# A change to a kernel

A Trainium2 kernel in raw Bass. Each change is traced through the code before it is run; then its result is given, and at the end why.

## The inputs

From the reference program:

~~~python
kernel_name = 'mk_lm_tower_d1_tok_ids512_r4_3dceb4'
~~~

The reference program's inputs, by name, type and shape:

~~~text
x: int32 [8, 512]
mask_BS_i1_0: int32 [8, 512]
itok_BS_0_999: int32 [8, 512]
itok_BS_0_63: int32 [8, 512]
mask_BS_i0_1: int32 [8, 512]
mask_BS_b0_1: bool [8, 512]
L0_tok_emb: float32 [128, 192]
L0_tok_Wq: float32 [2, 192, 192]
L0_tok_bq: float32 [2, 192]
L0_tok_Wk: float32 [2, 192, 192]
L0_tok_bk: float32 [2, 192]
L0_tok_Wv: float32 [2, 192, 192]
L0_tok_bv: float32 [2, 192]
L0_tok_Wo: float32 [2, 192, 192]
L0_tok_bo: float32 [2, 192]
L0_tok_W1: float32 [2, 768, 192]
L0_tok_b1: float32 [2, 768]
L0_tok_W2: float32 [2, 192, 768]
L0_tok_b2: float32 [2, 192]
L0_tok_g1: float32 [2, 192]
L0_tok_beta1: float32 [2, 192]
L0_tok_g2: float32 [2, 192]
L0_tok_beta2: float32 [2, 192]
L0_tok_gf: float32 [192]
L0_tok_betaf: float32 [192]
L0_tok_Wc: float32 [128, 192]
L0_tok_bc: float32 [128]
L0_attn_ind: float32 [128, 128]
L0_attn_a1_in_w: float32 [384, 128]
L0_attn_a1_in_b: float32 [384]
L0_attn_a1_out_w: float32 [128, 128]
L0_attn_a1_out_b: float32 [128]
L0_attn_a1_ln1_g: float32 [128]
L0_attn_a1_ln1_b: float32 [128]
L0_attn_a1_ln2_g: float32 [128]
L0_attn_a1_ln2_b: float32 [128]
L0_attn_a1_l1_w: float32 [512, 128]
L0_attn_a1_l1_b: float32 [512]
L0_attn_a1_l2_w: float32 [128, 512]
L0_attn_a1_l2_b: float32 [128]
L0_attn_a2_in_w: float32 [384, 128]
L0_attn_a2_in_b: float32 [384]
L0_attn_a2_out_w: float32 [128, 128]
L0_attn_a2_out_b: float32 [128]
L0_attn_a2_ln1_g: float32 [128]
L0_attn_a2_ln1_b: float32 [128]
L0_attn_a2_ln2_g: float32 [128]
L0_attn_a2_ln2_b: float32 [128]
L0_attn_a2_l1_w: float32 [512, 128]
L0_attn_a2_l1_b: float32 [512]
L0_attn_a2_l2_w: float32 [128, 512]
L0_attn_a2_l2_b: float32 [128]
L0_ffn_ln_g: float32 [128]
L0_ffn_ln_b: float32 [128]
L0_ffn_wg_group: float32 [128, 4]
L0_ffn_wg_inner: float32 [4, 128, 8]
L0_ffn_W1: float32 [4, 8, 128, 512]
L0_ffn_b1: float32 [4, 8, 512]
L0_ffn_W2: float32 [4, 8, 512, 128]
L0_ffn_b2: float32 [4, 8, 128]
L0_ffn_gln_g: float32 [4, 128]
L0_ffn_gln_b: float32 [4, 128]
~~~

## The kernel

This version passes the check below. Parts that the changes do not touch are left out, as marked.

~~~python
from contextlib import ExitStack
import numpy as np
import concourse.bass as bass
from concourse import mybir
F32, F32R, BF16 = mybir.dt.float32, mybir.dt.float32r, mybir.dt.bfloat16
I32, U8 = mybir.dt.int32, mybir.dt.uint8
ALU, ACT, AX = mybir.AluOpType, mybir.ActivationFunctionType, mybir.AxisListType
P = 128
B, S = 8, 512
NT = S // P
NB = 2
VOCAB = 128
D, H, DH = 192, 12, 16
KT = 2
DP = D // KT
LAYERS, FF = 2, 768
FC = FF // P
E = 128
IH = E // DH
IF = 512 // P
G, X, XH = 4, 8, 512
XC = XH // P
# ... lines 23 to 28 stand in the diff
        self.nc, self.name, self.ctx, self.outer, self.sems = nc, name, ctx, outer, {}
        self.sem_ctx = ctx if rounds else outer
        self.done, self.go, self.seen = (self.lasting(x) for x in ("round_done", "round_go", "round_seen"))
    def sb(self, name, shape, dt=F32):
        return self.ctx.enter_context(self.nc.sbuf_tensor(f"{self.name}_{name}", shape, dt))
    def psum(self, name):
        return self.ctx.enter_context(self.nc.psum_tensor(f"{self.name}_{name}", [P, 512], F32))
    def lasting(self, name):
        return self.outer.enter_context(self.nc.semaphore(f"{self.name}_{name}"))
    def sem(self, name):
        self.sems[name] = self.sem_ctx.enter_context(self.nc.semaphore(f"{self.name}_{name}"))
        return self.sems[name]
    def wait_lasting(self, eng, sem, value):
        eng.wait_ge(sem, value)
        eng.sem_inc(self.seen, 1)
    def end_round(self, eng, i):
        eng.drain().then_inc(self.done, 1)
        eng.wait_ge(self.go, i + 1)
        eng.sem_inc(self.seen, 1)
    def zero_round(self, pool, i):
        pool.drain().then_inc(self.done, 1)
        pool.wait_ge(self.done, i * 5 + 5)
        pool.sem_inc(self.seen, 1)
        for s in self.sems.values():
            pool.sem_clear(s)
        pool.sem_inc(self.go, 1)
class Chain:
    def __init__(self, eng, sem):
        self.eng, self.sem, self.n = eng, sem, 0
    def mark(self, ins):
        self.n += 1
        ins.then_inc(self.sem, 1)
        return self.n
    def after(self, n=None):
        self.eng.wait_ge(self.sem, self.n if n is None else n)
# ... lines 64 to 77 left out
    def take(self, eng, key):
        n = self.number[key]
        eng.wait_ge(self.full[n % self.ring], n // self.ring + 1)
        return self.banks[n % self.ring]
    def copied(self, ins, key):
        ins.then_inc(self.free[self.number[key] % self.ring], 1)
    def wait_copied(self, eng, key):
        n = self.number[key]
        eng.wait_ge(self.free[n % self.ring], n // self.ring + 1)
def embed(nc, a, outer):
    with ExitStack() as ctx:
        ph = Phase(nc, "embed", ctx, outer, rounds=False)
# ... lines 90 to 96 left out
        kb = ph.sb("kb", [B, 2, S + 2])
        banks = [ph.psum(f"bank{b}") for b in range(RING)]
        loaded, pad_in, stored = ph.sem("loaded"), ph.sem("pad_in"), ph.sem("stored")
        casted, hot, biased = ph.sem("casted"), ph.sem("hot"), ph.sem("biased")
        tiles = Tiles(ph, banks, [t for t in range(N // P // 2)])
        block = ctx.enter_context(nc.Block())
        @block.sync
        def _(sp):
            sp.dma_start(emb[:, :], a["emb"]).then_inc(loaded, 16)
            sp.dma_start(vocab[:, :], a["iota"]).then_inc(loaded, 16)
# ... lines 107 to 118 stand in the diff
            for c in range(8):
# ... lines 120 to 124 left out
            dve.wait_ge(pad_in, 16)
# ... lines 126 to 131 left out
            dve.tensor_scalar(kb[:, 1, 0:S], padf[:, :], -10000.0, None, ALU.mult).then_inc(biased, 1)
# ... lines 133 to 149 left out
def tower(nc, a, outer):
    with ExitStack() as ctx:
        ph = Phase(nc, "tower", ctx, outer)
# ... lines 153 to 159 stand in the diff
        mask = ph.sb("mask", [P, 2, P], BF16)
        onerow = ph.sb("onerow", [1, P], F32R)
        onesr = ph.sb("onesr", [1, S])
# ... lines 163 to 165 left out
        half = ph.sb("half", [P, NT])
        x = [ph.sb(f"x{s}", [P, NT, D]) for s in range(NB)]
        xb = [ph.sb(f"xb{s}", [P, NT, D]) for s in range(NB)]
        xT = [ph.sb(f"xT{s}", [DP, KT, S]) for s in range(NB)]
        qk = ph.sb("qk", [DP, 4, KT, S], F32R)
        q_st = [ph.sb(f"q_st{s}", [P, H // 2, S], F32R) for s in range(NB)]
        k_st = [ph.sb(f"k_st{s}", [P, H // 2, S + 2], F32R) for s in range(NB)]
# ... lines 173 to 175 left out
        padrow = ph.sb("padrow", [1, NB, S], F32R)
# ... lines 177 to 187 left out
        ogm = ph.sb("ogm", [H, D])
        st6, mv = ph.sb("st6", [P, NB, NT, 6]), ph.sb("mv", [P, NB, NT, 2])
# ... lines 190 to 196 stand in the diff
        QUERY_TILES = (1, 0, 2, 3)
# ... lines 198 to 224 left out
                    order.append(("rows", s, row_tile(k)))
# ... lines 226 to 235 left out
        tiles = Tiles(ph, banks, order)
        o_full, o_free = ph.sem("o_full"), ph.sem("o_free")
        o_clear = ph.lasting("o_clear")
# ... lines 239 to 245 stand in the diff
        xb_ready, xb2_ready = ph.sem("xb_ready"), ph.sem("xb2_ready")
# ... lines 247 to 249 left out
        normed, moments, roots = ph.sem("normed"), ph.sem("moments"), ph.sem("roots")
        dve_chain, pool_chain = ph.sem("dve_chain"), ph.sem("pool_chain")
# ... lines 252 to 257 stand in the diff
        def stack(buf, h):
            return buf[64 * (h % 2):64 * (h % 2) + 3 * DH + 1, h // 2, :]
        @block.sync
        def _(sp):
            for dst, src in ((ident, "ident"), (identb, "identb"), (heads, "heads"), (headrow, "headrow")):
                sp.dma_start(dst[:], a[src]).then_inc(consts_in, 16)
            sp.dma_start(mask[:, :, :], a["mask"]).then_inc(consts_in, 16)
            sp.wait_ge(consts_set, 1)
            for s in range(NB):
                for par in range(2):
# ... lines 268 to 315 stand in the diff
            pool.memset(half[:, :], -0.5).then_inc(consts_set, 1)
            pool.memset(ones12[:, :], 1.0).then_inc(consts_set, 1)
            pool.memset(onerow[:, :].bitcast(F32), 1.0).then_inc(consts_set, 1)
# ... lines 319 to 335 stand in the diff
                        if s:
                            tiles.take(pool, ("sg", s - 1))
                        for w in range(2):
                            for m in range(KT):
# ... lines 340 to 345 stand in the diff
                        for par in range(2):
                            for j in range(2):
                                if s + par + j:
                                    pool.wait_ge(kglob, 4 * s + 2 * par + j)
                                pool.tensor_copy(
                                    k_st[s][64 * par:64 * par + 3 * DH, :, S + j:S + j + 1],
                                    k_st[s][64 * par:64 * par + 3 * DH, :, 0:1].bitcast(F32)).then_inc(kglob, 1)
                    for s in range(NB):
                        for i in range(NT):
# ... lines 355 to 358 left out
                            if n:
                                tiles.wait_copied(pool, ("rows", (n - 1) // NT, (n - 1) % NT))
# ... lines 361 to 398 stand in the diff
                for t in range(n):
                    mm = pe.transpose(bank[0:DP, t * P:t * P + P], tile_of(src, t), ident[:, :])
                tiles.filled(mm, key)
# ... lines 402 to 410 left out
            with pe.Fori(0, LAYERS) as layer:
# ... lines 412 to 421 stand in the diff
                        for w in range(2):
                            for m in range(KT):
                                key = ("qk", s, w, m)
# ... lines 425 to 435 left out
                                       v[s][0:1, 0, :, :].rearrange("p h w -> p (h w)"), start=True, stop=True)
# ... lines 437 to 443 stand in the diff
                                pe.matmul(bank[:, :], qg[:, w, m, :], qk[:, kw, m, :], start=(n == 0), stop=False)
                                n += 1
                        mm = pe.matmul(bank[:, :], onerow[:, :], padrow[:, s, :], start=False, stop=True)
                        tiles.filled(mm, ("sg", s))
# ... lines 448 to 454 stand in the diff
                                bl = blocks(i)
# ... lines 456 to 514 left out
                                key = ("rows", s, row_tile(k))
# ... lines 516 to 526 left out
                    for s in range(NB):
                        for k in range(KT):
                            tiles.wait_copied(pe, ("oT", s, k))
# ... lines 530 to 536 stand in the diff
                        for k in range(KT):
# ... lines 538 to 545 left out
                    for s in range(NB):
                        for c in range(FC):
                            tiles.wait_copied(pe, ("up", s, c))
# ... lines 549 to 554 stand in the diff
                with act.Fori(0, ROUNDS) as r:
                    ph.wait_lasting(act, weights_in, NW * (layer + 1))
                    ph.wait_lasting(act, wq_scaled, layer + 1)
                    for s in range(NB):
                        bank = tiles.take(act, ("xT", s, 0))
                        tiles.copied(act.activation(xT[s][:, 0, :], bank[0:DP, :], ACT.Copy), ("xT", s, 0))
                    for s in range(NB):
                        for w in range(2):
                            for m in range(KT):
                                bank = tiles.take(act, ("qk", s, w, m))
                                if s:
                                    act.wait_ge(qk_out, 64 * s)
# ... lines 567 to 595 left out
                                    tiles.take(act, ("rows", (n - 2) // NT, (n - 2) % NT))
# ... lines 597 to 606 left out
                    for s in range(NB):
                        for c in range(0, FC, 2):
                            bank = tiles.take(act, ("up", s, c))
# ... lines 610 to 619 stand in the diff
                dve.tensor_scalar(cols[:, 0, :], cols[:, 0, :], DH ** -0.5, None, ALU.mult).then_inc(wq_scaled, 1)
                with dve.Fori(0, ROUNDS) as r:
                    ph.wait_lasting(dve, wq_scaled, layer + 1)
                    ch = Chain(dve, dve_chain)
# ... lines 624 to 629 stand in the diff
                                dve.wait_ge(split_hi, s * 4 + w * KT + m + 1)
                                key = ("qk", s, w, m)
                                bank = tiles.take(dve, key)
# ... lines 633 to 638 stand in the diff
                                v[s][:, 2 * t:2 * t + 2, :, 0:DH],
                                bank[:, 0:2 * D].rearrange("p (t h d) -> p t h d", t=2, d=DH),
# ... lines 641 to 653 left out
                    for s in range(NB):
                        def gather(i):
                            n = s * NT + i
                            dve.wait_ge(glob_ready, n + 1)
                            bank = tiles.take(dve, ("rows", s, i))
                            tiles.copied(dve.tensor_tensor(
                                osum[:, :, :], bank[:, 0:H * 32].rearrange("p (h w) -> p h w", w=32)[:, :, 0:W17],
                                glob[:, :, :], ALU.add), ("rows", s, i))
# ... lines 662 to 668 stand in the diff
                                .then_inc(o_tok, 1)
                        for k in range(STEPS + LAG_V + LAG_R + 1):
# ... lines 671 to 687 left out
                            if LAG_T <= k < STEPS + LAG_T and (k - LAG_T) % 2 == 0:
                                kt = k - LAG_T
                                bank = tiles.take(dve, ("pT", s, kt))
                                w_ = len(blocks(step(kt)[1])) * P
# ... lines 692 to 698 stand in the diff
                                dve.wait_ge(base_sem, s + 1)
                                tiles.take(dve, (("oT", "x1T")[ln], s, KT - 1))
                                if ln:
                                    dve.wait_ge(xb2_ready, s + 1)
                            tiles.copied(dve.tensor_tensor(
                                x[s][:, 2 * t:2 * t + 2, :].rearrange("p t d -> p (t d)"), bank[:, 0:2 * D],
# ... lines 705 to 731 stand in the diff
                                                       cols[:, 3, 1:2], ALU.mult, ALU.add), ("x1T", s, 1))
                    for s in range(NB):
                        for c in range(1, FC, 2):
                            bank = tiles.take(dve, ("up", s, c))
# ... lines 736 to 745 stand in the diff
        wc = ph.sb("wc", [DP, KT, E])
        fcols = ph.sb("fcols", [DP, 2, KT])
# ... lines 748 to 758 left out
        half = ph.sb("half", [P, NT])
# ... lines 760 to 763 left out
        def two(name, shape, dt=F32):
            return [ph.sb(f"{name}{s}", shape, dt) for s in range(NB)]
        x, xT = two("x", [P, NT, D]), two("xT", [DP, KT, S])
# ... lines 767 to 788 left out
        st6, mv = ph.sb("st6", [P, NB, NT, 6]), ph.sb("mv", [P, NB, NT, 2])
        rstd = ph.sb("rstd", [P, NB, NT])
# ... lines 791 to 794 left out
        seqs = range(NB)
# ... lines 796 to 814 left out
        tiles = Tiles(ph, banks, order)
        LNS = {(n, s): i * NB + s for i, n in enumerate(
            ("final", "x2", "x3", "y1", "h1", "y2", "x5", "z")) for s in seqs}
        ROWS = {"y1": 1, "h1": 1}
# ... lines 819 to 825 stand in the diff
        o1_full, o1_free, o2_full, o2_free = (ph.sem(n) for n in ("o1_full", "o1_free", "o2_full", "o2_free"))
        o_clear = ph.lasting("o_clear")
        moments, roots, normed = ph.sem("moments"), ph.sem("roots"), ph.sem("normed")
# ... lines 829 to 831 left out
        dve_chain, pool_chain = ph.sem("dve_chain"), ph.sem("pool_chain")
        stored = ph.sem("stored")
        block = ctx.enter_context(nc.Block())
        ROUNDS = B // NB
        BQ, BK, LG1, LB1, LG2, LB2 = range(6)
        BV, BOUT, BL2 = range(3)
# ... lines 838 to 841 left out
        def stack(buf, head):
            return buf[64 * (head % 2):64 * (head % 2) + 3 * DH, head // 2, :]
        def restack(sp, buf, src_of, sem):
            for row in range(3):
                src = src_of(row).rearrange("(c par d) q -> par d c q", par=2, d=DH)
                for par in range(2):
                    p = 64 * par + DH * row
                    sp.dma_start(buf[p:p + DH, :, :].bitcast(F32), src[par]).then_inc(sem, 16)
        @block.sync
        def _(sp):
            for dst, src in loads:
                sp.dma_start(dst[:], a[src]).then_inc(weights_in, 16)
            sp.wait_ge(points, 10)
            for w in range(2):
# ... lines 856 to 866 stand in the diff
# ... lines 867 to 877 left out
                for s in seqs:
                    sp.wait_ge(base_ready, s + 1)
                    sp.dma_start(seq(a["base"], s).rearrange("o p t d -> (o p) t d"), base[s][:, :, :])\
                        .then_inc(stored, 16)
                    sp.wait_ge(z_ready, s + 1)
                    sp.dma_start(seq(a["z"], s).rearrange("o p t d -> (o p) t d"), z[s][:, :, :])\
                        .then_inc(stored, 16)
                for s in seqs:
                    tiles.wait_copied(sp, ("zT", s))
                    sp.dma_start(seq(a["zT"], s).rearrange("o p q -> (o p) q"), hid2[s][:, 1, :])\
                        .then_inc(stored, 16)
                for s in seqs:
                    sp.wait_ge(gates_set, s + 1)
                    sp.dma_start(seq(a["gates"], s).rearrange("o p t d -> (o p) t d"), gates[s][:, :, :])\
                        .then_inc(stored, 16)
                for s in seqs:
                    tiles.wait_copied(sp, ("giT", s))
# ... lines 895 to 900 stand in the diff
            for s in seqs:
                pool.memset(v1[s][:, :, :, DH:W17], 1.0).then_inc(consts_set, 1)
                pool.memset(v2[s][:, :, DH:W17], 1.0).then_inc(consts_set, 1)
            pool.wait_ge(consts_set, 1 + 2 * NB)
            pool.wait_ge(points, 2)
            pool.tensor_scalar(rstd[:, 0, 0:1], mv[:, 0, 0:1, 1], EPS, None, ALU.add).then_inc(points, 1)
            pool.wait_ge(points, 3)
            pool.tensor_tensor(rstd[:, 0, 0:1], rstd[:, 0, 0:1], half[:, 0:1], ALU.pow).then_inc(points, 1)
            with pool.Fori(0, ROUNDS) as r:
                ch = Chain(pool, pool_chain)
                def root(name):
                    n = ROWS.get(name, NT)
                    for s in seqs:
                        pool.wait_ge(moments, LNS[name, s] + 1)
                        ch.mark(pool.tensor_scalar(rstd[:, s, 0:n], mv[:, s, 0:n, 1], EPS, None, ALU.add))
                        ch.after()
                        pool.tensor_tensor(rstd[:, s, 0:n], rstd[:, s, 0:n], half[:, 0:n], ALU.pow)\
                            .then_inc(roots, 1)
# ... lines 919 to 983 left out
                        bank = tiles.claim(pe, ("xT", s, k))
                        for t in range(NT):
                            mm = pe.transpose(bank[0:DP, t * P:t * P + P], x[s][:, t, k * DP:k * DP + DP], ident[:, :])
                        tiles.filled(mm, ("xT", s, k))
                for s in seqs:
                    for k in range(KT):
                        tiles.wait_copied(pe, ("xT", s, k))
# ... lines 991 to 1170 left out
                    bank = tiles.take(act, ("xT", s, 0))
# ... lines 1172 to 1258 left out
        def _(dve):
# ... lines 1260 to 1276 left out
            with dve.Fori(0, ROUNDS) as r:
# ... lines 1278 to 1280 left out
                def layernorm(name, src, dst):
                    n = ROWS.get(name, NT)
                    for s in seqs:
                        for t in range(n):
                            ins = dve.bn_stats(st6[:, s, t, :], src[s][:, t, :])
                        ch.mark(ins)
                        ch.after()
                        for t in range(n):
                            ins = dve.bn_aggr(mv[:, s, t, :], st6[:, s, t, :])
                        ins.then_inc(moments, 1)
                    for s in seqs:
                        dve.wait_ge(moments, LNS[name, s] + 1)
                        dve.wait_ge(roots, LNS[name, s] + 1)
                        for t in range(n):
                            ins = dve.tensor_scalar(dst[s][:, t, :], src[s][:, t, :], mv[:, s, t, 0:1],
                                                    rstd[:, s, t:t + 1], ALU.subtract, ALU.mult)
                        ins.then_inc(normed, 1)
                    for s in seqs:
                        dve.wait_ge(normed, LNS[name, s] + 1)
                def low(key, dst, high, bias, n, width=S):
                    dve.wait_ge(split_hi, n)
# ... lines 1302 to 1304 left out
                def values(key, dst, row, n):
                    bank = tiles.take(dve, key)
# ... lines 1307 to 1313 stand in the diff
                    tiles.copied(dve.tensor_scalar(xT[s][:, 1, :], bank[0:DP, :], fcols[:, 0, 1:2], fcols[:, 1, 1:2],
                                                   ALU.mult, ALU.add), ("xT", s, 1))
# ... lines 1316 to 1450 left out
def experts(nc, a, outer):
    with ExitStack() as ctx:
        ph = Phase(nc, "experts", ctx, outer)
# ... lines 1454 to 1456 left out
        NCH, NTT, TC = N // 512, N // P, 512 // P
# ... lines 1458 to 1470 left out
        half = ph.sb("half", [P, TC])
        st6, mv, rstd = ph.sb("st6", [P, 2, TC, 6]), ph.sb("mv", [P, 2, TC, 2]), ph.sb("rstd", [P, 2, TC])
        y = [ph.sb(f"y{j}", [P, TC, E]) for j in range(2)]
        banks = [ph.psum(f"bank{b}") for b in range(8)]
        CH = X * NCH
        LAST = CH - NCH
# ... lines 1477 to 1488 left out
        tiles = Tiles(ph, banks, order)
        loaded, half_set = ph.lasting("loaded"), ph.lasting("half_set")
        z_in, z_hi, z_lo = ph.lasting("z_in"), ph.lasting("z_hi"), ph.lasting("z_lo")
        stored = ph.lasting("stored")
# ... lines 1493 to 1496 left out
        moments, roots, shifted = (ph.sem(n) for n in ("moments", "roots", "shifted"))
        added, dve_chain, pool_chain = ph.sem("added"), ph.sem("dve_chain"), ph.sem("pool_chain")
# ... lines 1499 to 1516 left out
                def load_weights(e):
                    if e >= 2:
                        sp.wait_ge(w_lo, 2 * (e - 1))
                    sp.dma_start(w1[:, e % 2, :], a["ew1"][grp, e].rearrange("o p n -> (o p) n"))\
                        .then_inc(w_in[e % 2], 16)
                    sp.dma_start(w2[:, e % 2, :, :], a["ew2"][grp, e].rearrange("o p k n -> (o p) k n"))\
                        .then_inc(w_in[e % 2], 16)
# ... lines 1524 to 1529 left out
                        tiles.wait_copied(sp, ("down", q - NG))
# ... lines 1531 to 1548 left out
                        tiles.take(pool, ("down", (e - 1) * NCH - 1))
# ... lines 1550 to 1558 left out
                        tiles.wait_copied(pool, ("down", q - 1))
# ... lines 1560 to 1605 left out
                        bank = tiles.claim(pe, ("down", q1))
# ... lines 1607 to 1612 left out
                        tiles.filled(mm, ("down", q1))
# ... lines 1614 to 1636 left out
                            tiles.take(act, ("down", q - 2))
# ... lines 1638 to 1643 left out
        def _(dve):
# ... lines 1645 to 1650 left out
            with dve.Fori(0, G) as g:
# ... lines 1652 to 1666 left out
                for q in range(STEPS):
# ... lines 1668 to 1676 left out
                        bank = tiles.take(dve, ("down", q1))
# ... lines 1678 to 1700 left out
                    if (c := ending(q, 4)) is not None:
                        dve.wait_ge(shifted, c + 1)
                        for t in range(TC):
                            row = out[:, c * TC + t, :]
                            ins = dve.scalar_tensor_tensor(row, y[c % 2][:, t, :], gw[:, c * TC + t, :],
# ... lines 1706 to 1708 left out
def pack_tower(inp):
    def arr(n):
        return np.asarray(inp["L0_tok_" + n])
# ... lines 1712 to 1716 left out
    def on_all(v):
        return np.broadcast_to(v[:, None, :], (v.shape[0], P, v.shape[1]))
    return {
        "wqk": np.stack([by_in(arr("Wq"), DP), by_in(arr("Wk"), DP)], 2),
# ... lines 1721 to 1727 stand in the diff
        "ids": np.broadcast_to(np.asarray(inp["x"]).reshape(1, B * S), (P, B * S)),
        "pad": np.asarray(inp["mask_BS_b0_1"]),
    }
def pack_induce(inp):
    def arr(n):
        return np.asarray(inp["L0_" + n])
    def both(f, axis=1):
        return np.stack([f("attn_a1_"), f("attn_a2_")], axis)
    def on_all(v):
        return np.broadcast_to(v[None], (P,) + v.shape)
    def cols(*names):
        return np.stack([arr(n) for n in names], 1)
    ln = ("ln1_g", "ln1_b", "ln2_g", "ln2_b")
# ... lines 1741 to 1758 left out
    def arr(n):
        return np.asarray(inp["L0_ffn_" + n])
# ... lines 1761 to 1770 left out
def constants():
# ... lines 1772 to 1774 left out
    return {
# ... lines 1776 to 1778 left out
        "heads": heads.reshape(KT, DP, H).transpose(1, 0, 2).copy(),
        "headrow": heads.T.copy(),
# ... lines 1781 to 1787 stand in the diff
}
def build(nc, a):
    for name, shape in SCRATCH.items():
# ... lines 1791 to 1809 left out
~~~

## The check

Each version is built for the chip and then run in the instruction-level simulator with its race detector on. The run must end, and the outputs must be finite and agree with the reference within bounds. A version can fail by a data race, a semaphore race, a deadlock, NaN or inf, wrong values, a read of memory that it has not written, or a refusal by the build. The simulator fills memory that was never written with NaN and refuses most reads of bytes that still belong to an earlier tile.

## Change 1, to the kernel above

~~~diff
--- before.py
+++ after.py
@@ -23,6 +23,8 @@
 W17 = DH + 1
 EPS = 1e-5
 NEG = -1e9
+X_SLOTS = (LAYERS + 1) * B + NB
+KB_SLOTS = LAYERS * B + NB
 RING = 6
 class Phase:
     def __init__(self, nc, name, ctx, outer, rounds=True):
@@ -107,12 +109,16 @@
             sp.dma_start(ids[:, :], a["ids"]).then_inc(loaded, 16)
             sp.dma_start(pad[:, :], a["pad"]).then_inc(pad_in, 16)
             sp.wait_ge(biased, 5)
-            sp.dma_start(a["kb"], kb[:, :, :]).then_inc(stored, 16)
+            for slot in range(0, KB_SLOTS, B):
+                n = min(B, KB_SLOTS - slot)
+                sp.dma_start(a["kb"][slot:slot + n], kb[0:n, :, :]).then_inc(stored, 16)
             for b in range(B):
                 for t in (2 * b, 2 * b + 1):
                     tiles.wait_copied(sp, t)
                 sp.dma_start(a["x"][b], x[:, NT * b:NT * b + NT, :]).then_inc(stored, 16)
-            sp.wait_ge(stored, 16 * (B + 1))
+            for b in range(NB):
+                sp.dma_start(a["x"][X_SLOTS - NB + b], x[:, NT * b:NT * b + NT, :]).then_inc(stored, 16)
+            sp.wait_ge(stored, 16 * (-(-KB_SLOTS // B) + B + NB))
         @block.vector
         def _(dve):
             dve.wait_ge(loaded, 48)
@@ -153,7 +159,8 @@
         wqk = ph.sb("wqk", [DP, 2, KT, D])
         wvo = ph.sb("wvo", [DP, 2, KT, D])
         w1, w2 = ph.sb("w1", [DP, KT, FF]), ph.sb("w2", [P, FC, D])
-        rows = ph.sb("rows", [P, 7, D])
+        rows = ph.sb("rows", [P, 5, D])
+        rows2 = ph.sb("rows2", [P, 2, D])
         cols = ph.sb("cols", [DP, 4, KT])
         b1c = ph.sb("b1c", [P, FC])
         ident, identb = ph.sb("ident", [P, P]), ph.sb("identb", [P, P], BF16)
@@ -190,7 +197,8 @@
         rstd = ph.sb("rstd", [P, NB, NT])
         banks = [ph.psum(f"bank{b}") for b in range(RING)]
         obank = [ph.psum(f"obank{b}") for b in range(2)]
-        BV, BO, G1, BE1, B2, G2, BE2 = range(7)
+        BV, BO, G1, BE1, B2 = range(5)
+        G2, BE2 = range(2)
         STEPS = NT * H
         LAG_T, LAG_V = 2, 4
         LAG_R = 2
@@ -239,7 +247,8 @@
         weights_in, consts_in = ph.lasting("weights_in"), ph.lasting("consts_in")
         ones_in = ph.lasting("ones_in")
         consts_set, wq_scaled = ph.lasting("consts_set"), ph.lasting("wq_scaled")
-        x_in, kb_in, pad_in, x_out = ph.sem("x_in"), ph.sem("kb_in"), ph.sem("pad_in"), ph.sem("x_out")
+        x_in, kb_in, pad_in = ph.lasting("x_in"), ph.lasting("kb_in"), ph.lasting("pad_in")
+        x_out, x_stored, rows2_in = ph.lasting("x_out"), ph.sem("x_stored"), ph.lasting("rows2_in")
         split_hi = ph.sem("split_hi")
         qk_out, stacked = ph.sem("qk_out"), ph.sem("stacked")
         kglob = ph.sem("kglob")
@@ -252,6 +261,7 @@
         x_final = ph.sem("x_final")
         block = ctx.enter_context(nc.Block())
         ROUNDS = B // NB
+        LAST = LAYERS * ROUNDS
         NW = 7 * 16
         def blocks(i):
             return range(max(i - 1, 0), min(i + 2, NT))
@@ -268,48 +278,74 @@
                     p = 64 * par + 3 * DH
                     for c in range(H // 2):
                         sp.dma_start(q_st[s][p:p + 1, c, :].bitcast(F32), onesr[:, :]).then_inc(ones_in, 16)
-            with sp.Fori(0, LAYERS) as layer:
-                lay = bass.ds(layer, 1)
+            def slot(t, n):
+                return t[n:n + 1] if isinstance(n, int) else t[bass.ds(n, 1)]
+            def load_weights(layer):
                 for dst, src in ((wqk, "wqk"), (wvo, "wvo"), (w1, "w1"), (w2, "w2"), (rows, "rows"),
                                  (cols, "cols"), (b1c, "b1c")):
-                    view = a[src][lay]
-                    names = "abcd"[:len(view.shape) - 1]
-                    view = view.rearrange(f"o {' '.join(names)} -> (o {names[0]}) {' '.join(names[1:])}")
-                    sp.dma_start(dst[:], view).then_inc(weights_in, 16)
-                with sp.Fori(0, ROUNDS) as r:
-                    def seq(t, s):
-                        return t[bass.ds(r * NB + s, 1)]
-                    for s in range(NB):
-                        sp.dma_start(x[s][:, :, :], seq(a["x"], s).rearrange("o p t d -> (o p) t d"))\
-                            .then_inc(x_in, 16)
-                    for s in range(NB):
-                        for par in range(2):
-                            p = 64 * par + 3 * DH
-                            sp.dma_start(k_st[s][p:p + 1, :, :].bitcast(F32),
-                                         seq(a["kb"], s)[:, 0:1, :].broadcast_to([1, H // 2, S + 2]))\
-                                .then_inc(kb_in, 16)
-                        sp.dma_start(padrow[:, s, :].bitcast(F32), seq(a["kb"], s)[:, 1, 0:S]).then_inc(pad_in, 16)
-                    for s in range(NB):
-                        for w in range(2):
-                            for m in range(KT):
-                                tiles.wait_copied(sp, ("qk", s, w, m))
-                        for w in range(4):
-                            sp.dma_start(a["qk"][s, w].rearrange("(m p) q -> p m q", p=DP),
-                                         qk[:, w, :, :].bitcast(F32)).then_inc(qk_out, 16)
-                        sp.wait_ge(qk_out, 64 * (s + 1))
-                        for buf, parts in ((q_st[s], (0, 1, 0)), (k_st[s], (2, 2, 3))):
-                            for row, w in enumerate(parts):
-                                src = a["qk"][s, w].rearrange("(c par d) q -> par d c q", par=2, d=DH)
-                                for par in range(2):
-                                    p = 64 * par + DH * row
-                                    sp.dma_start(buf[p:p + DH, :, 0:S].bitcast(F32), src[par])\
-                                        .then_inc(stacked, 16)
-                    for s in range(NB):
-                        sp.wait_ge(x_final, s + 1)
-                        sp.dma_start(seq(a["x"], s).rearrange("o p t d -> (o p) t d"), x[s][:, :, :])\
-                            .then_inc(x_out, 16)
-                    sp.wait_ge(x_out, 16 * NB)
-                    ph.end_round(sp, layer * ROUNDS + r)
+                    sp.dma_start(dst[:], a[src][layer]).then_inc(weights_in, 16)
+            def load_rows2(layer):
+                sp.dma_start(rows2[:], a["rows2"][layer]).then_inc(rows2_in, 16)
+            def load_sequences(i):
+                for s in range(NB):
+                    sp.dma_start(xb[s][:, :, :], slot(a["x"], i * NB + s).rearrange("o p t d -> (o p) t d"))\
+                        .then_inc(x_in, 16)
+                for s in range(NB):
+                    for par in range(2):
+                        p = 64 * par + 3 * DH
+                        sp.dma_start(k_st[s][p:p + 1, :, :].bitcast(F32),
+                                     slot(a["kb"], i * NB + s)[:, 0:1, :].broadcast_to([1, H // 2, S + 2]))\
+                            .then_inc(kb_in, 16)
+                    sp.dma_start(padrow[:, s, :].bitcast(F32), slot(a["kb"], i * NB + s)[:, 1, 0:S])\
+                        .then_inc(pad_in, 16)
+            def store_sequences(i):
+                for s in range(NB):
+                    sp.wait_ge(x_final, s + 1)
+                    dst = slot(a["x"], (i - 1 + ROUNDS) * NB + s)
+                    sp.dma_start(dst.rearrange("o p t d -> (o p) t d"), x[s][:, :, :]).then_inc(x_out, 16)
+            def round_(i, first=False, new_layer=None):
+                for s in range(NB):
+                    for w in range(2):
+                        for m in range(KT):
+                            tiles.wait_copied(sp, ("qk", s, w, m))
+                    for w in range(4):
+                        sp.dma_start(a["qk"][s, w].rearrange("(m p) q -> p m q", p=DP),
+                                     qk[:, w, :, :].bitcast(F32)).then_inc(qk_out, 16)
+                    sp.wait_ge(qk_out, 64 * (s + 1))
+                    for buf, parts in ((q_st[s], (0, 1, 0)), (k_st[s], (2, 2, 3))):
+                        for row, w in enumerate(parts):
+                            src = a["qk"][s, w].rearrange("(c par d) q -> par d c q", par=2, d=DH)
+                            for par in range(2):
+                                p = 64 * par + DH * row
+                                sp.dma_start(buf[p:p + DH, :, 0:S].bitcast(F32), src[par])\
+                                    .then_inc(stacked, 16)
+                if not first:
+                    store_sequences(i)
+                    ph.wait_lasting(sp, x_out, 16 * NB * i)
+                sp.sem_inc(x_stored, 1)
+                if new_layer is not None:
+                    load_rows2(new_layer)
+                    sp.wait_ge(rows2_in, 16 * (new_layer + 1))
+                for s in range(NB):
+                    for t in range(2):
+                        tiles.wait_copied(sp, ("down", s, t))
+                load_sequences(i + 1)
+                ph.end_round(sp, i)
+            load_sequences(0)
+            for layer in range(LAYERS):
+                first = layer * ROUNDS
+                load_weights(layer)
+                if layer == 0:
+                    load_rows2(0)
+                round_(first, first=layer == 0, new_layer=layer if layer else None)
+                with sp.Fori(first + 1, first + ROUNDS) as i:
+                    round_(i)
+            store_sequences(LAST)
+            sp.wait_ge(x_out, 16 * NB * LAST)
+            sp.wait_ge(x_in, 16 * NB * (LAST + 1))
+            sp.wait_ge(kb_in, 16 * 2 * NB * (LAST + 1))
+            sp.wait_ge(pad_in, 16 * NB * (LAST + 1))
+            ph.end_round(sp, LAST)
         @block.gpsimd
         def _(pool):
             pool.memset(onesr[:, :], 1.0).then_inc(consts_set, 1)
@@ -319,17 +355,30 @@
             pool.memset(qg[:, :, :, :].bitcast(F32), 0.0).then_inc(consts_set, 1)
             for s in range(NB):
                 pool.memset(v[s][:, :, :, DH:W17], 1.0).then_inc(consts_set, 1)
+                pool.memset(x[s][:, :, :], 0.0).then_inc(consts_set, 1)
             pool.wait_ge(consts_in, 80)
+            pool.wait_ge(rows2_in, 16)
+            def root(ch, n, s):
+                pool.wait_ge(moments, n + 1)
+                ch.mark(pool.tensor_scalar(rstd[:, s, :], mv[:, s, :, 1], EPS, None, ALU.add))
+                ch.after()
+                pool.tensor_tensor(rstd[:, s, :], rstd[:, s, :], half[:, :], ALU.pow).then_inc(roots, 1)
+            def finish(ch, s):
+                pool.wait_ge(normed, s + 1)
+                ch.mark(pool.tensor_tensor(x[s][:, :, :], x[s][:, :, :],
+                                           rows2[:, G2:G2 + 1, :].broadcast_to([P, NT, D]), ALU.mult))
+                ch.after()
+                pool.tensor_tensor(x[s][:, :, :], x[s][:, :, :],
+                                   rows2[:, BE2:BE2 + 1, :].broadcast_to([P, NT, D]), ALU.add)\
+                    .then_inc(x_final, 1)
             with pool.Fori(0, LAYERS) as layer:
                 with pool.Fori(0, ROUNDS) as r:
-                    pool.wait_ge(consts_set, 5 + NB)
+                    pool.wait_ge(consts_set, 5 + 2 * NB)
                     ch = Chain(pool, pool_chain)
                     ph.wait_lasting(pool, weights_in, NW * (layer + 1))
-                    for s in range(NB):
-                        pool.wait_ge(x_in, 16 * NB)
-                        pool.tensor_tensor(xb[s][:, :, :], x[s][:, :, :],
-                                           rows[:, BO:BO + 1, :].broadcast_to([P, NT, D]), ALU.add)\
-                            .then_inc(xb_ready, 1)
+                    ph.wait_lasting(pool, x_in, 16 * NB * (layer * ROUNDS + r + 1))
+                    for s in range(NB):
+                        root(ch, s, s)
                     for s in range(NB):
                         for m in range(KT):
                             tiles.wait_copied(pool, ("qk", s, 0, m))
@@ -340,6 +389,13 @@
                                 pool.tensor_scalar(qg[:, w, m, 0:H], heads[:, m, :],
                                                    qk[:, w, m, 0:1].bitcast(F32), None, ALU.mult)\
                                     .then_inc(qg_ready, 1)
+                        finish(ch, s)
+                    for s in range(NB):
+                        for k in range(KT):
+                            tiles.take(pool, ("xT", s, k))
+                        pool.tensor_tensor(xb[s][:, :, :], xb[s][:, :, :],
+                                           rows[:, BO:BO + 1, :].broadcast_to([P, NT, D]), ALU.add)\
+                            .then_inc(xb_ready, 1)
                     for s in range(NB):
                         pool.wait_ge(stacked, 16 * 12 * (s + 1))
                         pool.wait_ge(qg_ready, 4 * NB)
@@ -361,38 +417,30 @@
                             pool.tensor_tensor(glob[:, :, :], v0[:, s, :, :],
                                                prob[i % 2][:, :, 0:1].broadcast_to([P, H, W17]), ALU.mult)\
                                 .then_inc(glob_ready, 1)
-                    for ln in range(2):
-                        for s in range(NB):
-                            n = ln * NB + s
-                            pool.wait_ge(moments, n + 1)
-                            ch.mark(pool.tensor_scalar(rstd[:, s, :], mv[:, s, :, 1], EPS, None, ALU.add))
-                            ch.after()
-                            pool.tensor_tensor(rstd[:, s, :], rstd[:, s, :], half[:, :], ALU.pow)\
-                                .then_inc(roots, 1)
-                        for s in range(NB):
-                            n = ln * NB + s
-                            g, be = ((G1, BE1), (G2, BE2))[ln]
-                            pool.wait_ge(normed, n + 1)
-                            dst = (xb, x)[ln][s]
-                            ch.mark(pool.tensor_tensor(dst[:, :, :], x[s][:, :, :],
-                                                       rows[:, g:g + 1, :].broadcast_to([P, NT, D]), ALU.mult))
-                            ch.after()
-                            last = pool.tensor_tensor(dst[:, :, :], dst[:, :, :],
-                                                      rows[:, be:be + 1, :].broadcast_to([P, NT, D]), ALU.add)
-                            if ln == 0:
-                                ch.mark(last)
+                    for s in range(NB):
+                        root(ch, NB + s, s)
+                    for s in range(NB):
+                        pool.wait_ge(normed, NB + s + 1)
+                        for row, op in ((G1, ALU.mult), (BE1, ALU.add), (B2, ALU.add)):
+                            ins = pool.tensor_tensor(xb[s][:, :, :], (x if row == G1 else xb)[s][:, :, :],
+                                                     rows[:, row:row + 1, :].broadcast_to([P, NT, D]), op)
+                            if row == B2:
+                                ins.then_inc(xb2_ready, 1)
+                            else:
+                                ch.mark(ins)
                                 ch.after()
-                                pool.tensor_tensor(dst[:, :, :], dst[:, :, :],
-                                                   rows[:, B2:B2 + 1, :].broadcast_to([P, NT, D]), ALU.add)\
-                                    .then_inc(xb2_ready, 1)
-                            else:
-                                last.then_inc(x_final, 1)
                     ph.zero_round(pool, layer * ROUNDS + r)
+            ch = Chain(pool, pool_chain)
+            for s in range(NB):
+                root(ch, s, s)
+            for s in range(NB):
+                finish(ch, s)
+            ph.zero_round(pool, LAST)
         @block.tensor
         def _(pe):
             pe.wait_ge(consts_in, 80)
             pe.wait_ge(ones_in, 16 * NB * H)
-            pe.wait_ge(consts_set, 5 + NB)
+            pe.wait_ge(consts_set, 5 + 2 * NB)
             pe.wait_ge(o_clear, 2)
             def transposes(key, src, tile_of, n):
                 bank = tiles.claim(pe, key)
@@ -412,10 +460,10 @@
                 with pe.Fori(0, ROUNDS) as r:
                     ph.wait_lasting(pe, weights_in, NW * (layer + 1))
                     ph.wait_lasting(pe, wq_scaled, layer + 1)
-                    pe.wait_ge(x_in, 16 * NB)
+                    ph.wait_lasting(pe, x_in, 16 * NB * (layer * ROUNDS + r + 1))
                     for s in range(NB):
                         for k in range(KT):
-                            transposes(("xT", s, k), x[s], lambda b_, t, k=k: b_[:, t, k * DP:k * DP + DP], NT)
+                            transposes(("xT", s, k), xb[s], lambda b_, t, k=k: b_[:, t, k * DP:k * DP + DP], NT)
                     for s in range(NB):
                         for k in range(KT):
                             tiles.wait_copied(pe, ("xT", s, k))
@@ -437,7 +485,7 @@
                         tiles.filled(mm, ("v0", s))
                         bank = tiles.claim(pe, ("sg", s))
                         pe.wait_ge(qg_ready, 4 * (s + 1))
-                        pe.wait_ge(pad_in, 16 * NB)
+                        ph.wait_lasting(pe, pad_in, 16 * NB * (layer * ROUNDS + r + 1))
                         n = 0
                         for m in range(KT):
                             for w, kw in ((0, 2), (1, 2), (0, 3)):
@@ -448,7 +496,7 @@
                     for s in range(NB):
                         pe.wait_ge(stacked, 16 * 12 * (s + 1))
                         pe.wait_ge(kglob, 4 * (s + 1))
-                        pe.wait_ge(kb_in, 16 * 2 * NB)
+                        ph.wait_lasting(pe, kb_in, 16 * 2 * NB * (layer * ROUNDS + r + 1))
                         for k in range(STEPS + LAG_V + LAG_R):
                             if k < STEPS:
                                 _, i, h = step(k)
@@ -530,7 +578,7 @@
                         for t in range(2):
                             rows_product(("o", s, t), xT[s], wvo[:, 1, :, :], KT, D)
                     for s in range(NB):
-                        pe.wait_ge(normed, s + 1)
+                        pe.wait_ge(normed, NB + s + 1)
                         for k in range(KT):
                             transposes(("x1T", s, k), x[s], lambda b_, t, k=k: b_[:, t, k * DP:k * DP + DP], NT)
                     for s in range(NB):
@@ -549,6 +597,7 @@
                         for t in range(2):
                             rows_product(("down", s, t), hid[s], w2, FC, D)
                     ph.end_round(pe, layer * ROUNDS + r)
+            ph.end_round(pe, LAST)
         @block.scalar
         def _(act):
             with act.Fori(0, LAYERS) as layer:
@@ -610,10 +659,27 @@
                             tiles.copied(act.activation(hid[s][:, c, :], bank[:, :], ACT.Relu,
                                                         bias=b1c[:, c:c + 1]), ("up", s, c))
                     ph.end_round(act, layer * ROUNDS + r)
+            ph.end_round(act, LAST)
         @block.vector
         def _(dve):
             for bank in obank:
                 dve.memset(bank[:, :], 0.0).then_inc(o_clear, 1)
+            dve.wait_ge(consts_set, 5 + 2 * NB)
+            def statistics(ch, s):
+                for t in range(NT):
+                    ins = dve.bn_stats(st6[:, s, t, :], x[s][:, t, :])
+                ch.mark(ins)
+                ch.after()
+                for t in range(NT):
+                    ins = dve.bn_aggr(mv[:, s, t, :], st6[:, s, t, :])
+                ins.then_inc(moments, 1)
+            def normalise(n, s):
+                dve.wait_ge(moments, n + 1)
+                dve.wait_ge(roots, n + 1)
+                for t in range(NT):
+                    ins = dve.tensor_scalar(x[s][:, t, :], x[s][:, t, :], mv[:, s, t, 0:1],
+                                            rstd[:, s, t:t + 1], ALU.subtract, ALU.mult)
+                ins.then_inc(normed, 1)
             with dve.Fori(0, LAYERS) as layer:
                 ph.wait_lasting(dve, weights_in, NW * (layer + 1))
                 dve.tensor_scalar(wqk[:, 0, :, :], wqk[:, 0, :, :], DH ** -0.5, None, ALU.mult)
@@ -624,6 +690,8 @@
                     for s in range(NB):
                         bank = tiles.take(dve, ("xT", s, 1))
                         tiles.copied(dve.tensor_copy(xT[s][:, 1, :], bank[0:DP, :]), ("xT", s, 1))
+                    for s in range(NB):
+                        statistics(ch, s)
                     for s in range(NB):
                         for w in range(2):
                             for m in range(KT):
@@ -633,6 +701,7 @@
                                 tiles.copied(dve.scalar_tensor_tensor(
                                     qk[:, 2 * w + 1, m, :], bank[0:DP, :], cols[:, w, m:m + 1],
                                     qk[:, 2 * w, m, :].bitcast(F32), ALU.add, ALU.subtract), key)
+                        normalise(s, s)
                         for t in range(2):
                             bank = tiles.take(dve, ("v", s, t))
                             tiles.copied(dve.tensor_tensor(
@@ -662,7 +731,7 @@
                             tiles.wait_copied(dve, ("rows", s, i))
                             ch.mark(dve.reciprocal(orec[:, :], osum[:, :, DH]))
                             ch.after()
-                            dve.wait_ge(xb_ready, NB)
+                            dve.wait_ge(x_stored, 1)
                             dve.tensor_tensor(x[s][:, QUERY_TILES[i], :].rearrange("p (h d) -> p h d", d=DH),
                                               osum[:, :, 0:DH],
                                               orec[:, :, None].broadcast_to([P, H, DH]), ALU.mult)\
@@ -692,7 +761,7 @@
                                 tiles.copied(dve.tensor_copy(probT[kt % 4][:, 0:w_], bank[:, 0:w_]), ("pT", s, kt))
                             if row_tile(k - 1) is not None:
                                 gather(row_tile(k - 1))
-                    def layernorm(ln, key, base_sem, s):
+                    def residual(ln, key, base_sem, s):
                         for t in range(2):
                             bank = tiles.take(dve, (key, s, t))
                             if t == 0:
@@ -705,27 +774,14 @@
                                 xb[s][:, 2 * t:2 * t + 2, :].rearrange("p t d -> p (t d)"), ALU.add), (key, s, t))
                         for t in range(2):
                             tiles.wait_copied(dve, (key, s, t))
-                        for t in range(NT):
-                            ins = dve.bn_stats(st6[:, s, t, :], x[s][:, t, :])
-                        ch.mark(ins)
-                        ch.after()
-                        for t in range(NT):
-                            ins = dve.bn_aggr(mv[:, s, t, :], st6[:, s, t, :])
-                        ins.then_inc(moments, 1)
-                    def normalise(ln, s):
-                        dve.wait_ge(moments, ln * NB + s + 1)
-                        dve.wait_ge(roots, ln * NB + s + 1)
-                        for t in range(NT):
-                            ins = dve.tensor_scalar(x[s][:, t, :], x[s][:, t, :], mv[:, s, t, 0:1],
-                                                    rstd[:, s, t:t + 1], ALU.subtract, ALU.mult)
-                        ins.then_inc(normed, 1)
                     for s in range(NB):
                         bank = tiles.take(dve, ("oT", s, 1))
                         tiles.copied(dve.tensor_copy(xT[s][:, 1, :], bank[0:DP, :]), ("oT", s, 1))
                     for s in range(NB):
-                        layernorm(0, "o", xb_ready, s)
-                    for s in range(NB):
-                        normalise(0, s)
+                        residual(0, "o", xb_ready, s)
+                        statistics(ch, s)
+                    for s in range(NB):
+                        normalise(NB + s, s)
                     for s in range(NB):
                         bank = tiles.take(dve, ("x1T", s, 1))
                         tiles.copied(dve.tensor_scalar(xT[s][:, 1, :], bank[0:DP, :], cols[:, 2, 1:2],
@@ -736,10 +792,14 @@
                             tiles.copied(dve.tensor_scalar(hid[s][:, c, :], bank[:, :], b1c[:, c:c + 1], 0.0,
                                                            ALU.add, ALU.max), ("up", s, c))
                     for s in range(NB):
-                        layernorm(1, "down", xb2_ready, s)
-                    for s in range(NB):
-                        normalise(1, s)
+                        residual(1, "down", xb2_ready, s)
                     ph.end_round(dve, layer * ROUNDS + r)
+            ch = Chain(dve, dve_chain)
+            for s in range(NB):
+                statistics(ch, s)
+            for s in range(NB):
+                normalise(s, s)
+            ph.end_round(dve, LAST)
 def induce(nc, a, outer):
     with ExitStack() as ctx:
         ph = Phase(nc, "induce", ctx, outer)
@@ -819,7 +879,7 @@
         weights_in, points = ph.lasting("weights_in"), ph.lasting("points")
         consts_set, scaled = ph.lasting("consts_set"), ph.lasting("scaled")
         q1_out, q1_in = ph.lasting("q1_out"), ph.lasting("q1_in")
-        x_in, split_hi = ph.sem("x_in"), ph.sem("split_hi")
+        x_in, split_hi = ph.lasting("x_in"), ph.sem("split_hi")
         kq_out, stacked = ph.sem("kq_out"), ph.sem("stacked")
         k2_out, stacked2 = ph.sem("k2_out"), ph.sem("stacked2")
         rowmax, expd2 = ph.sem("rowmax"), ph.sem("expd2")
@@ -856,11 +916,19 @@
                 sp.dma_start(a["q1"][w], q1[:, w, :].bitcast(F32)).then_inc(q1_out, 16)
             sp.wait_ge(q1_out, 32)
             restack(sp, q1_st, lambda row: a["q1"][(0, 1, 0)[row]], q1_in)
+            def load_x(r):
+                for s in seqs:
+                    n = LAYERS * B + r * NB + s
+                    src = a["x"][n:n + 1] if isinstance(n, int) else a["x"][bass.ds(n, 1)]
+                    sp.dma_start(x[s][:, :, :], src.rearrange("o p t d -> (o p) t d")).then_inc(x_in, 16)
+            load_x(0)
             with sp.Fori(0, ROUNDS) as r:
                 def seq(t, s):
                     return t[bass.ds(r * NB + s, 1)]
                 for s in seqs:
-                    sp.dma_start(x[s][:, :, :], seq(a["x"], s).rearrange("o p t d -> (o p) t d")).then_inc(x_in, 16)
+                    for k in range(KT):
+                        tiles.take(sp, ("xT", s, k))
+                load_x(r + 1)
                 for s in seqs:
                     for key in ("k1", "q2"):
                         tiles.wait_copied(sp, (key, s))
@@ -895,6 +963,7 @@
                     sp.dma_start(seq(a["giT"], s).rearrange("o p q -> (o p) q"), giT[s][:, :]).then_inc(stored, 16)
                 sp.wait_ge(stored, 16 * 5 * NB)
                 ph.end_round(sp, r)
+            sp.wait_ge(x_in, 16 * NB * (ROUNDS + 1))
         @block.gpsimd
         def _(pool):
             pool.memset(half[:, :], -0.5).then_inc(consts_set, 1)
@@ -1307,7 +1376,7 @@
                     tiles.copied(dve.tensor_tensor(
                         dst, bank[:, 0:n * E].rearrange("p (t h d) -> p t h d", t=n, d=DH),
                         row.broadcast_to([P, n, E]).rearrange("p t (h d) -> p t h d", d=DH), ALU.add), key)
-                dve.wait_ge(x_in, 16 * NB)
+                ph.wait_lasting(dve, x_in, 16 * NB * (r + 1))
                 layernorm("final", x, x)
                 for s in seqs:
                     bank = tiles.take(dve, ("xT", s, 1))
@@ -1721,7 +1790,8 @@
         "wvo": np.stack([by_in(arr("Wv"), DP), by_in(arr("Wo"), DP)], 2),
         "w1": by_in(arr("W1"), DP),
         "w2": by_in(arr("W2"), P),
-        "rows": np.stack([on_all(arr(n)) for n in ("bv", "bo", "g1", "beta1", "b2", "g2", "beta2")], 2),
+        "rows": np.stack([on_all(arr(n)) for n in ("bv", "bo", "g1", "beta1", "b2")], 2),
+        "rows2": np.stack([on_all(arr(n)) for n in ("g2", "beta2")], 2),
         "cols": np.stack([by_feature(arr(n), DP) for n in ("bq", "bk", "g1", "beta1")], 2),
         "b1c": by_feature(arr("b1"), P),
         "emb": arr("emb"),
@@ -1781,7 +1851,7 @@
         "iota": np.arange(P, dtype=np.float32)[:, None].copy(),
     }
 SCRATCH = {
-    "x": (B, P, NT, D), "kb": (B, 2, S + 2), "qk": (NB, 4, D, S),
+    "x": (X_SLOTS, P, NT, D), "kb": (KB_SLOTS, 2, S + 2), "qk": (NB, 4, D, S),
     "q1": (2, E, P), "kq": (NB, 4, E, S), "k2": (NB, 2, E, P),
     "base": (B, P, NT, E), "z": (B, P, NT, E), "zT": (B, E, S), "gates": (B, P, NT * (G + 1), X),
     "giT": (B, G * X, S),
~~~

### Trace

1. Hunks in order.
- Constants X_SLOTS = 26 and KB_SLOTS = 18.
- Embed: `kb` goes out in blocks, two extra `x` slots are written, and the `stored` total changes.
- Tower tiles: `rows` shrinks to 5 rows, `rows2` holds G2/BE2.
- Semaphores: x_in, kb_in, pad_in and x_out become lasting; x_stored and rows2_in are new; LAST = 8.
- Sync queue: loads go to `xb` one round ahead, and stores lag one round.
- Pool: `root`/`finish` for the previous round run early, and an epilogue is added. `x` is memset, so consts_set reaches 5 + 2*NB.
- PE: transposes read `xb`; waits use running totals and normed NB+s+1.
- ACT: one extra end_round.
- DVE: `statistics`/`normalise` run early; the x_stored wait replaces xb_ready; an epilogue is added.
- Induce: x is prefetched with a lasting x_in.
- Packing and SCRATCH follow.

2. Embed counts. `range(0, 18, 8)` gives slots 0, 8, 16 with n = 8, 8, 2, so three DMAs. Then 8 x stores and 2 more at slots 24 and 25. The wait is 16*(3+8+2) = 208, and 13 DMAs give 208. The blocks start at multiples of 8, so kb slot 8+b holds sequence b. Slots 16 and 17 hold sequences 0 and 1.

3. Are the x slots right? Round i loads slots 2i and 2i+1. The store in round i goes to (i-1+4)*2+s. i=1 stores 8,9 (round 0's result), i=4 stores 14,15, i=7 stores 20,21, and the epilogue i=8 stores 22,23. Loads of 8,9 are issued at the end of round 3; they were stored in round 1 and covered by `ph.wait_lasting(sp, x_out, 16 * NB * i)`. The prefetch in round 7 reads 16,17, stored in round 5. Induce reads 16 to 23, then 24,25 for the unused last prefetch, which embed wrote. Kb's highest slot is 17 of 18. Nothing unwritten or out of bounds is read.

4. Totals of the lasting semaphores. x_out: round 4 waits 128, and rounds 1 to 4 issued 8 stores, 128. LAST waits 256 against 16 stores. x_in: round i waits 32*(i+1), with 2 loads per round; at the end 288 = 18*16. kb_in: four loads per round, 64*(i+1), finally 576. pad_in finally 288. Each consumer wants the complete sum of everything issued so far, so the Trainium skill's warning in "DMA: Bandwidth & Descriptors" about partial counts with a shared semaphore does not bite. The next increments come only after "down" is copied, behind the PE and pool waits.

5. May the sync queue overwrite xb, the k_st bias row and padrow at the end of round i? It waits `tiles.wait_copied(sp, ("down", s, t))` for all four tiles. Those copies are the DVE residual adds, the last readers of xb. DVE had waited xb2_ready, so pool's writes to xb are over. PE issued the sg and score matmuls before the down matmuls, and the TensorE page states that matmuls complete in program order. Thus padrow and partition 64*par+48 of k_st are free. Pool's kglob copies touch only the 48 partitions before that row. The prefetch may cross end_round, but its semaphores are not cleared.

6. xb at the start of a round. PE waits x_in and transposes xb. Pool adds BO in place only after `tiles.take(pool, ("xT", s, k))`, meaning the transposes are complete for both k, and after its own x_in wait. residual(0) waits xb_ready s+1. The read-modify-write is fenced.

7. x in round 0. The memset raises consts_set: onesr, half, ones12, onerow, qg make 5, then v and x twice, total 9. DVE waits 9 before its first bn_stats. Variance is 0, rstd = (1e-5)^-0.5, about 316, and the result 0*316 = 0 is finite. finish turns it into beta2, and nobody stores it.

8. Early norm, middle round. DVE runs statistics(0), statistics(1), so moments = 2; pool makes roots = 2. DVE copies qk(0), then normalise(0) waits moments 1 and roots 1, normed = 1. Pool issues qg(0), then finish(0) waits normed 1. PE's sg(0) needs qg_ready 4, issued before finish(0). Pool at s=1 takes sg(0), issues qg, then finish(1) waits normed 2, which DVE gives after qk(1). DVE's qk(1) needs split_hi from ACT, which needs qk_out 64 from the sync queue, which needs only qk(0) copies. No cycle closes.

9. x_stored. Sync issues the restacking DMAs of both sequences before it waits x_final, so scores can start. DVE's gather waits x_stored 1; that needs x_final 2, hence normed 2, which DVE already gave. For i >= 1, x_out completion precedes the increment, so DVE does not overwrite x while the store reads it.

10. In round 0 the sync queue increments x_stored without any x_final wait. Can DVE's gather write x[s] while pool's finish still works on it? gather waits `glob_ready, n + 1`. Pool raises it with a product issued after both finish calls. Each Q7 core serves its instructions in order and an instruction completes only when all eight are done, per "GPSIMD Engine Reference". Hence glob_ready implies the earlier adds are complete. This order is indirect, but it holds.

11. Later norm. Pool root(ch, NB+s, s) waits moments 3, 4; DVE normalise(NB+s, s) waits roots 3, 4; PE and pool wait normed NB+s+1. rstd is rewritten only after DVE's earlier normalise, since moments 3 follows it on DVE. Pool's xb chain has ch.after between the three rows. residual(1) writes x after x1T full and xb2_ready.

12. rows2. Round 4 must finish layer 0's last pair with layer 0's g2/beta2. `load_rows2(new_layer)` follows store_sequences(4), which waited x_final 2, so both finish calls are over. Sync waits 32 before end_round, so round 5 sees layer 1. The epilogue uses layer 1. `rows` and the other weights are reloaded after end_round(3), when no reader is left, and finish does not read `rows`. Packed shapes are (L,P,5,D) and (L,P,2,D), matching the tiles; total bytes are unchanged.

13. Round accounting. All five engines reach LAST: done = 45 = 8*5+5, go = 9. The epilogue has fresh chains and cleared moments, roots and normed; normalise(s, s) and finish use values 1 and 2. Sync waits x_out, x_in, kb_in and pad_in before the phase ends, so no DMA is left running into reused SBUF.

14. Induce. load_x(0), then in round r load_x(r+1) after both xT tiles of each sequence are full. The DVE norm preceded those transposes. DVE waits 32*(r+1); the end waits 160 = 10 loads. Whether a later, left-out line reads x[s] after xT cannot be seen; the printed lines show only the norm and the transposes.

15. Weighing. No count disagrees and no cycle was found. The riskiest accesses are the prefetch into xb/k_st, closed by the wait on ("down", s, t), and the round 0 gather, closed by glob_ready. Remaining doubt lies in induce's unseen lines and in how strictly the detector takes pool's completion order. The forecast is a pass.

Verdict before the run: it passes the check (chance of passing: 80 in 100).

### Result

The version passed the check.

## Why change 1 passed

A near version failed with a data race:

~~~text
RaceCondition: Single-core race (core 0)
READ(tower_x0) without proper synchronization with prior op WRITE(tower_x0) which is DVE instruction #250, but this READ is only synchronized with DVE instructions through #249.
Prior Instruction I-3494 : DVE TensorTensor wait:S[tower_full5]>=38 out=[dt.float32@tower_x0_set:[[768, 128], [1, 384]]] in=[dt.float32@tower_bank2_set:[[512, 128], [1, 384]], dt.float32@tower_xb0_set:[[768, 128], [1, 384]]] op=AluOpType.add  update:S[tower_free2]++1
[cut]
~~~

From that version to this one:

~~~diff
--- before.py
+++ after.py
@@ -579,5 +579,5 @@
                             rows_product(("o", s, t), xT[s], wvo[:, 1, :, :], KT, D)
                     for s in range(NB):
-                        pe.wait_ge(normed, s + 1)
+                        pe.wait_ge(normed, NB + s + 1)
                         for k in range(KT):
                             transposes(("x1T", s, k), x[s], lambda b_, t, k=k: b_[:, t, k * DP:k * DP + DP], NT)
~~~

The change keeps one count, `normed`, for two norms per round. DVE now runs `normalise(s, s)` early for the previous pair, which takes `normed` to 1 and 2. The attention norm, `normalise(NB + s, s)`, takes it to 3 and 4. PE reads `x[s]` for the x1T transposes between the residual add and the feed-forward, so it must wait for 3 and 4. The line `pe.wait_ge(normed, NB + s + 1)` asks for exactly that.

The near version kept `pe.wait_ge(normed, s + 1)`. In the old code that value meant the attention norm. After the move it is already reached by the early norm, so the wait orders nothing after `residual`. Its message names a WRITE of `tower_x0` by a DVE TensorTensor add that takes a bank and `tower_xb0`, with the reader synchronised only through DVE #249, not #250. That add is the one in `residual`. The reader is cut off. It is likely the PE transpose of `x[0]`, since this wait is the only line that differs.

The rule comes from the code and the message: a cumulative count orders a reader only when its value cannot be reached before the write in question. Pool's reader moved with it: `pool.wait_ge(normed, NB + s + 1)`.

The trace in hindsight. The forecast was right. Step 11 holds the deciding fact, "PE and pool wait normed NB+s+1", and step 8 gives the other half, that the early norm brings `normed` to 2. The trace never joined them to say that a wait for s+1 would already be met, and step 15 named the prefetch and the round 0 gather as the riskiest instead. The pass settles, for the checker, step 14's open doubt about induce's left-out readers of `x[s]` and step 15's doubt about how pool's completion order is taken. It settles nothing about the chip.

To carry over. When a software-pipelining change adds earlier increments to a per-round semaphore, recompute the value at every remaining wait on it, on every engine, and check that the old value is not already reached before the write it should guard.
